# A change to a kernel

A Trainium2 kernel in raw Bass. Each change is traced through the code before it is run; then its result is given, and at the end why.

## The inputs

The reference program's inputs, by name, type and shape:

~~~text
x: float32 [2, 128, 256]
ctx_1024: float32 [2, 2048, 128]
mask_BxS2_bf1: bool [2, 2048]
L0_xattn_Wq: float32 [256, 2048]
L0_xattn_Wk: float32 [128, 1024]
L0_xattn_Wv: float32 [128, 1024]
L0_xattn_Wo: float32 [2048, 256]
L0_attn_W_in: float32 [256, 512]
L0_attn_conv_w: float32 [256, 256, 4]
L0_attn_conv_b: float32 [256]
L0_attn_W_x: float32 [256, 160]
L0_attn_W_dt: float32 [128, 256]
L0_attn_b_dt: float32 [256]
L0_attn_A_log: float32 [256, 16]
L0_attn_D: float32 [256]
L0_attn_W_out: float32 [256, 256]
L0_ffn_w1: float32 [1024, 256]
L0_ffn_w2: float32 [256, 1024]
L1_xattn_Wq: float32 [256, 256]
L1_xattn_bq: float32 [256]
L1_xattn_Wk: float32 [128, 256]
L1_xattn_bk: float32 [256]
L1_xattn_Wv: float32 [128, 256]
L1_xattn_bv: float32 [256]
L1_xattn_Wkv_dca: float32 [128, 512]
L1_xattn_bkv_dca: float32 [512]
L1_xattn_qn_w: float32 [16]
L1_xattn_qn_b: float32 [16]
L1_xattn_kn_w: float32 [16]
L1_xattn_kn_b: float32 [16]
L1_xattn_kn_dca_w: float32 [16]
L1_xattn_kn_dca_b: float32 [16]
L1_xattn_Wo: float32 [256, 256]
L1_xattn_bo: float32 [256]
L1_attn_qkv: float32 [256, 768]
L1_attn_o_proj: float32 [256, 256]
L1_attn_gamma: float32 [256]
L1_attn_beta: float32 [256]
L1_ffn_gate_W_packed: int32 [2048, 128]
L1_ffn_gate_scales: float32 [2048, 8]
L1_ffn_up_W_packed: int32 [2048, 128]
L1_ffn_up_scales: float32 [2048, 8]
L1_ffn_down_W_packed: int32 [256, 1024]
L1_ffn_down_scales: float32 [256, 64]
L2_xattn_Wq: float32 [256, 2048]
L2_xattn_Wk: float32 [128, 1024]
L2_xattn_Wv: float32 [128, 1024]
L2_xattn_Wo: float32 [2048, 256]
L2_attn_q_w: float32 [256, 256]
L2_attn_q_b: float32 [256]
L2_attn_k_w: float32 [256, 256]
L2_attn_k_b: float32 [256]
L2_attn_v_w: float32 [256, 256]
L2_attn_v_b: float32 [256]
L2_attn_o_w: float32 [256, 256]
L2_attn_o_b: float32 [256]
L2_attn_q_norm_gamma: float32 [16]
L2_attn_q_norm_beta: float32 [16]
L2_attn_k_norm_gamma: float32 [16]
L2_attn_k_norm_beta: float32 [16]
L2_ffn_norm_w: float32 [256]
L2_ffn_router_w: float32 [32, 256]
L2_ffn_w1: float32 [32, 256, 256]
L2_ffn_w2: float32 [32, 128, 256]
L2_ffn_sg: float32 [256, 256]
L2_ffn_su: float32 [256, 256]
L2_ffn_sd: float32 [256, 256]
L3_xattn_Wq: float32 [256, 2048]
L3_xattn_Wk: float32 [128, 1024]
L3_xattn_Wv: float32 [128, 1024]
L3_xattn_Wo: float32 [2048, 256]
L3_attn_in_proj_w: float32 [1288, 256]
L3_attn_out_proj_w: float32 [256, 512]
L3_attn_D: float32 [8]
L3_attn_dt_bias: float32 [8]
L3_attn_A_log: float32 [8]
L3_attn_bnorm_w: float32 [128]
L3_attn_cnorm_w: float32 [128]
L3_attn_ln_w: float32 [256]
L3_attn_ln_b: float32 [256]
L3_ffn_gate_w: float32 [8, 256]
L3_ffn_w13: float32 [8, 512, 256]
L3_ffn_w2: float32 [8, 256, 256]
L3_ffn_sw1: float32 [256, 256]
L3_ffn_sw2: float32 [256, 256]
L3_ffn_sw3: float32 [256, 256]
L3_ffn_expert_bias: float32 [8]
~~~

## The kernel

This version passes the check below. Parts that the changes do not touch are left out, as marked.

~~~python
from collections import namedtuple
from contextlib import ExitStack
import numpy as np
import concourse.bass as bass
from concourse import mybir
from concourse.alu_op_type import AluOpType as ALU
ACT = mybir.ActivationFunctionType
AX_X = mybir.AxisListType.X
F32 = mybir.dt.float32
BF16 = mybir.dt.bfloat16
F16 = mybir.dt.float16
I32 = mybir.dt.int32
U8 = mybir.dt.uint8
P = 128
B = 2
D = 256
DC = D // P
T = B * P
# ... lines 19 to 42 left out
def begin(nc, stack, dram):
# ... lines 44 to 48 left out
    k.xn = sb("xn", [P, B, D])
    k.xnT = sb("xnT", [P, DC, T])
    k.ident = sb("ident", [P, P])
# ... lines 52 to 62 left out
    k.mv = sb("mv", [P, B, 2])
    k.std = sb("std", [P, 2, B])
    k.rstd = sb("rstd", [P, 2, B])
# ... lines 66 to 68 left out
    k.ps = stack.enter_context(nc.psum_tensor("ps", [P, 8, 512], F32))
# ... lines 70 to 81 left out
    k.ln = k.xt = 0
    return k
def moments(k, dve, chain, x):
    for b in range(B):
        last = k.nc.vector.bn_stats(k.stats[:, b, :], x[:, b, :])
    chain(last)
    for b in range(B):
        last = k.nc.vector.bn_aggr(k.mv[:, b, :], k.stats[:, b, :])
    chain(last)
def ln_vector(k, dve, x, out, eps, n):
    nc, g = k.nc, k.g
    chain = Chain(dve, g.dve_chain, k.dve_n)
    moments(k, dve, chain, x)
    nc.vector.tensor_scalar(k.rstd[:, 0, :], k.mv[:, :, 1], eps, None, ALU.add).then_inc(g.var_ready, 1)
# ... lines 96 to 104 stand in the diff
    k.nc.scalar.activation(k.std[:, 0, :], k.rstd[:, 0, :], ACT.Sqrt, bias=k.zero[:]).then_inc(k.g.std_ready, 1)
def ln_twice_vector(k, dve, x, once, twice, eps, n):
# ... lines 107 to 109 left out
    nc.vector.tensor_scalar(k.rstd[:, 0, :], k.mv[:, :, 1], eps, None, ALU.add)
    nc.vector.tensor_scalar(k.rstd[:, 1, :], k.mv[:, :, 1], 1.0 + eps, eps * eps, ALU.mult, ALU.add)\
        .then_inc(g.var_ready, 1)
    dve.wait_ge(g.std_ready, n + 1)
    chain(nc.vector.reciprocal(k.rstd[:], k.std[:]))
    for out, which in ((twice, 1), (once, 0)):
# ... lines 116 to 124 stand in the diff
    act.wait_ge(k.g.var_ready, n + 1)
    k.nc.scalar.activation(k.std[:], k.rstd[:], ACT.Sqrt, bias=k.zero[:]).then_inc(k.g.std_ready, 1)
def keep_busy(k, bank, count, data=None):
    for _ in range(count):
# ... lines 129 to 143 stand in the diff
    for name in names:
        src = k.dram[name]
        n = src.shape[1]
        dst = k.arena[slot][:, at:at + n]
        if src.dtype != F32:
            dst = dst.bitcast(src.dtype)
        if dst.dtype == I32:
            sp.dma_start(dst, src).then_inc(k.g.codes_loaded, 16)
        elif src.shape[0] == 8:
            sp.dma_start(dst[0:8, 0:MLP], src[:, 0:MLP]).then_inc(k.g.scale_rows, 16)
            for a in range(8):
                sp.dma_start(dst[16 * a:16 * a + 16, MLP:], src[a, MLP:].partition_broadcast(16)).then_inc(sem, 16)
                k.w_count[slot] += 16
        else:
            sp.dma_start(dst, src[0].partition_broadcast(P) if src.shape[0] == 1 else src).then_inc(sem, 16)
# ... lines 159 to 169 left out
    at, out = 0, []
# ... lines 171 to 199 left out
def xattn_layer(k, name, slot, loaded, stage_loads):
    nc, g = k.nc, k.g
    n = k.ln
    ps = k.ps
# ... lines 204 to 208 left out
    with ExitStack() as stack:
# ... lines 210 to 257 left out
        with nc.Block() as block:
# ... lines 259 to 306 left out
            def _(pe):
                nc.tensor.matmul(OUT, k.ident[:], k.zeros[:], start=True, stop=True, skip_group_check=True)
                still = k.zeros[:].bitcast(F16)[:, 0:512] if opening else None
# ... lines 310 to 316 stand in the diff
                    elif first:
# ... lines 318 to 322 left out
                    for h in range(2):
                        for c in range(DC):
                            last = nc.tensor.matmul(PREP[:, h * T:(h + 1) * T], wq[j][:, h, c, :], k.xnT[:, c, :],
# ... lines 326 to 440 left out
                out_last(1)
            @block.scalar
            def _(act):
                ln_scalar(k, act, n)
                xT_scalar(k, act, k.xnT, 0)
                nc.scalar.activation(unused[:], k.zero[:], ACT.Exp, bias=k.zero[:])
                def q_copy(i, j):
                    act.wait_ge(s.qT_psum, 2 * i + j + 1)
                    nc.scalar.copy(qT[:].rearrange("p h t -> p (h t)"), PREP).then_inc(s.qT_ready, 1)
# ... lines 450 to 461 left out
                def p_high(i, u, half, early):
                    at = slice(half * CTX // 2, (half + 1) * CTX // 2)
# ... lines 464 to 472 left out
                def values_copy(i, h, early):
# ... lines 474 to 476 left out
                    nc.scalar.copy(oh[:], TAIL[h % 2]).then_inc(s.oh_ready, 1)
                def last_copy(part, half):
                    act.wait_ge(s.last_psum, 2 * part + half + 1)
                    act.wait_ge(s.mixed, XH * B - 2)
                    nc.scalar.copy(pt[:, 1, part, half * KT // 2:(half + 1) * KT // 2, :], TURNED[2 * part + half])\
                        .then_inc((s.last_hi, s.last_lo1)[part], 1)
                if opening:
                    act.wait_ge(g.keys_loaded1, 16)
                    nc.scalar.copy(k.ctxT[:, 0, 1, :], raw_context(k, 1)[0]).then_inc(g.keys_high1, 1)
# ... lines 486 to 492 left out
                def values_copy_last(b):
# ... lines 494 to 496 left out
                    nc.scalar.copy(oh[:, at], TAIL[1 - b][:, at]).then_inc(s.oh_ready, 1)
# ... lines 498 to 520 left out
                if opening:
                    for b, (landed, done) in enumerate(((g.values_loaded0, g.values_high0), (g.values_loaded1, g.values_high1))):
                        act.wait_ge(landed, 16)
                        nc.scalar.copy(rows_of(0, b), raw_context(k, b)[1]).then_inc(done, 1)
# ... lines 525 to 542 left out
            def _(pool):
                if opening:
                    constants_pool(k, pool)
                    for b, done in enumerate((g.values_high0, g.values_high1)):
                        pool.wait_ge(done, 1)
                        for half in range(2):
                            at = slice(half * CTX // 2, (half + 1) * CTX // 2)
                            nc.gpsimd.tensor_tensor(rows_of(1, b)[:, at], raw_context(k, b)[1][:, at], rows_of(0, b)[:, at],
                                                    ALU.subtract).then_inc(g.values_low, 1)
# ... lines 552 to 554 left out
            def _(dve):
# ... lines 556 to 567 left out
                def q_low(i, j):
                    dve.wait_ge(s.qk_high, 2 * i + j + 1)
                    nc.vector.scalar_tensor_tensor(qk[:, j, 1, :, :].rearrange("p h t -> p (h t)"), PREP, QUP,
                                                   qk[:, j, 0, :, :].rearrange("p h t -> p (h t)"),
                                                   ALU.mult, ALU.subtract).then_inc(s.qk_ready, 1)
# ... lines 573 to 594 left out
                def p_low(i, u, half, early):
# ... lines 596 to 599 left out
                    nc.vector.scalar_tensor_tensor(pp[:, u % 2, 1, at], sm[:, u % 2, at], rr[:, u % 2:u % 2 + 1],
                                                   pp[:, u % 2, 0, at], ALU.mult, ALU.subtract).then_inc(s.p_low, 1)
# ... lines 602 to 621 left out
                def keys_low(b, half, high):
                    at = slice(half * CTX // 2, (half + 1) * CTX // 2)
                    dve.wait_ge((g.keys_high0, g.keys_high1)[b], high)
                    nc.vector.tensor_tensor(k.ctxT[:, 1, b, at], raw_context(k, b)[0][:, at], k.ctxT[:, 0, b, at],
                                            ALU.subtract).then_inc((g.keys_low0, g.keys_low1)[b], 1)
# ... lines 627 to 677 left out
def mamba_layer(k, name, slot, loaded, stage_loads):
    nc, g, ps, n = k.nc, k.g, k.ps, k.ln
# ... lines 680 to 685 left out
    with ExitStack() as stack:
# ... lines 687 to 715 left out
        with nc.Block() as block:
            @block.sync
            def _(sp):
                stage_loads(sp)
            @block.gpsimd
# ... lines 721 to 727 stand in the diff
                    pool.wait_ge(s.three_ready, i + 1)
                nc.gpsimd.tensor_copy(sel, three[:].rearrange("p (n o) -> p n o", o=1)
# ... lines 730 to 736 left out
                nc.gpsimd.tensor_tensor(split[64:96, 0, :], rest[64:96, :], split[64:96, 1, :], ALU.subtract)                    .then_inc(s.bc_split, 1)
            @block.tensor
            def _(pe):
                for _ in range(14):
# ... lines 741 to 747 stand in the diff
                            last = nc.tensor.matmul(ps[:, m // 2, (m % 2) * T:(m % 2 + 1) * T],
                                                    w_in[:, c, m * P:(m + 1) * P], k.xnT[:, c, :],
# ... lines 750 to 777 left out
                def spread(bank, first, sem):
# ... lines 779 to 804 left out
                for b in range(B):
                    for c in range(DC):
                        nc.tensor.matmul(ps[:, 4 + b, c * P:(c + 1) * P], xs[:, c, b * P:(b + 1) * P], k.ident[:],
                                         start=(c == 0), stop=False, skip_group_check=True)
                for i, (first, end) in enumerate(LAST_STATES):
# ... lines 810 to 819 left out
                                     start=False, stop=True, skip_group_check=True).then_inc(s.out_psum, 1)
            @block.scalar
            def _(act):
                ln_scalar(k, act, n)
                xT_scalar(k, act, k.xnT, 0)
                act.wait_ge(s.a_capped, 1)
                nc.scalar.activation(A[:], A[:], ACT.Exp, bias=k.zero[:]).then_inc(s.a_exp, 1)
                nc.scalar.activation(unused[:], k.zero[:], ACT.Silu, bias=k.zero[:])
                wait_weights(k, act, slot, loaded)
                act.wait_ge(s.xz_psum, 1)
                act.wait_ge(s.pad_zero, 1)
                for c in range(DC):
                    last = nc.scalar.copy(xcp[:, c, :, MK - 1:],
# ... lines 833 to 839 left out
                nc.scalar.copy(dr, ps[:, 3, 0:T]).then_inc(s.dr_ready, 1)
# ... lines 841 to 854 left out
                nc.scalar.copy(flat(sr[:]), ps[:, 1, :]).then_inc(s.gate_ready, 1)
# ... lines 856 to 871 left out
            def _(dve):
# ... lines 873 to 881 left out
                nc.vector.tensor_tensor(rest, ps[0:COPIES, 4, 0:T], split[:, 0, :], ALU.subtract).then_inc(s.bc_high, 1)
# ... lines 883 to 958 left out
def bit_layer(k, name, slot, loaded, stage_loads):
    nc, g, ps, n = k.nc, k.g, k.ps, k.ln
# ... lines 961 to 963 left out
    with ExitStack() as stack:
# ... lines 965 to 982 left out
        with nc.Block() as block:
# ... lines 984 to 1023 left out
            def _(act):
# ... lines 1025 to 1036 left out
                nc.scalar.copy(flat(xqT[:]), psb[:, 1, 0:DC * T]).then_inc(s.xqT_ready, 1)
# ... lines 1038 to 1046 left out
                for b in range(B):
                    act.wait_ge(s.hqT_psum, b + 1)
                    for half in range(2):
                        at = slice(half * FC // 2, (half + 1) * FC // 2)
                        nc.scalar.copy(hqT[:, at, b * P:(b + 1) * P], c3(psb[:, 6 + b, 0:FH], FC)[:, at, :])\
                            .then_inc(s.hqT_ready, 1)
            @block.vector
            def _(dve):
                nc.vector.memset(magic[:, 0:1], MAGIC)
                nc.vector.memset(magic[:, 1:2], -MAGIC)
                ln_vector(k, dve, k.x, k.xn, LN_EPS, n)
# ... lines 1058 to 1061 left out
                def act_scale(j, b, src):
                    chain(nc.vector.tensor_reduce(am[:, j, b:b + 1], src, AX_X, ALU.max, apply_absolute_value=True))
# ... lines 1064 to 1070 stand in the diff
                        .then_inc(s.xq_ready, 1)
                for b in range(B):
# ... lines 1073 to 1087 left out
def causal_layer(k, name, slot, loaded, stage_loads):
    nc, g, ps, n = k.nc, k.g, k.ps, k.ln
    qkv, wo, gamma, beta = pieces(k, slot, (DC * 3 * D, DC * D, DC, DC))
    qkv, wo = c3(qkv, DC), c3(wo, DC)
    with ExitStack() as stack:
# ... lines 1093 to 1106 left out
        with nc.Block() as block:
            @block.sync
            def _(sp):
                stage_loads(sp)
# ... lines 1111 to 1117 stand in the diff
                                                   y[:, b, c * P:(c + 1) * P], k.ident[:])
                last.then_inc(s.yT_psum, 1)
# ... lines 1120 to 1162 left out
            def _(act):
# ... lines 1164 to 1171 left out
                nc.scalar.copy(flat(qkT[:, 1, :, :]), ps[:, 2, :]).then_inc(s.q_ready, 1)
                act.wait_ge(s.v_psum, 1)
                nc.scalar.copy(flat(v[:]), ps[:, 3, :]).then_inc(s.v_ready, 1)
# ... lines 1175 to 1180 left out
                nc.scalar.copy(flat(pT[:]), ps[:, 5, 0:T]).then_inc(s.pT_ready, 1)
                act.wait_ge(s.o_psum, 1)
                nc.scalar.copy(flat(oT[:]), ps[:, 6, :]).then_inc(s.o_ready, 1)
# ... lines 1184 to 1210 left out
def fp4_layer(k, name, slot, loaded, stage_loads):
    nc, g, ps, n = k.nc, k.g, k.ps, k.ln
# ... lines 1213 to 1221 left out
    with ExitStack() as stack:
# ... lines 1223 to 1232 left out
        with nc.Block() as block:
# ... lines 1234 to 1242 left out
                                        pattern=[[-1, P]], channel_multiplier=16).then_inc(s.sel_ready, 1)
            @block.tensor
            def _(pe):
                keep_busy(k, 1, 12)
                xT_tensor(k, pe, k.xn, 0, n, cols=True)
                pe.wait_ge(g.scale_rows, 16)
# ... lines 1249 to 1255 stand in the diff
                for q in range(NG):
# ... lines 1257 to 1260 left out
                    for gu in range(2):
                        for c in range(DC):
                            last = nc.tensor.matmul(ps[:, BANKS[q % RING], gu * T:(gu + 1) * T],
                                                    wgu[:, gu, c, at:at + D - 1:2], k.xnT[:, c, :],
# ... lines 1265 to 1275 left out
            def _(act):
# ... lines 1277 to 1280 left out
                    nc.scalar.mul(ints[:, at:at + width], low, 4097.0).then_inc(s.z_ready, 1)
                act.wait_ge(g.codes_loaded, 16)
                spread(0)
                spread(1)
                xT_scalar(k, act, k.xnT, 0)
                for i in range(2, len(parts)):
                    spread(i)
                for q in range(NG):
                    act.wait_ge(s.g_psum, q + 1)
# ... lines 1290 to 1294 left out
            def _(dve):
                ln_vector(k, dve, k.x, k.xn, LN_EPS, n)
# ... lines 1297 to 1342 left out
NH, HW = 16, 16
# ... lines 1344 to 1349 left out
def heads_layer(k, name, slot, loaded, stage_loads):
    nc, g, ps, n = k.nc, k.g, k.ps, k.ln
    wq, wk, wv, wo, cols, bq, bk, bv, bo = pieces(k, slot, (DC * D,) * 4 + (4,) + (D,) * 4)
    wq, wk, wv, wo = (c3(w, DC) for w in (wq, wk, wv, wo))
    GROUPS = B * NH // 4
    with ExitStack() as stack:
# ... lines 1356 to 1372 left out
        with nc.Block() as block:
            @block.sync
            def _(sp):
                stage_loads(sp)
            @block.tensor
            def _(pe):
                keep_busy(k, 1, 5)
# ... lines 1380 to 1386 stand in the diff
                            last = nc.tensor.matmul(ps[:, 1 + b, j * D:(j + 1) * D], k.xnT[:, c, b * P:(b + 1) * P],
                                                    w[:, c, :], start=(c == 0), stop=(c == DC - 1))
                    last.then_inc(s.q_psum, 1)
                for b in range(B):
                    for c in range(DC):
                        last = nc.tensor.matmul(ps[:, 3, b * D:(b + 1) * D], k.xnT[:, c, b * P:(b + 1) * P],
                                                wv[:, c, :], start=(c == 0), stop=(c == DC - 1))
                last.then_inc(s.v_psum, 1)
                for b in range(B):
# ... lines 1396 to 1398 left out
                    for j in range(2):
                        for c in range(DC):
                            last = nc.tensor.transpose(ps[:, 4 + b, (j * DC + c) * P:(j * DC + c + 1) * P],
                                                       qk[:, b, j, 8 * c:8 * c + 8, :].rearrange("p h d -> p (h d)"),
                                                       k.ident[:])
# ... lines 1404 to 1438 left out
                for c in range(DC):
                    for b in range(B):
                        last = nc.tensor.transpose(ps[:, 4, c * T + b * P:c * T + (b + 1) * P],
                                                   of[:, b, c * P:(c + 1) * P], k.ident[:])
# ... lines 1443 to 1449 left out
                last.then_inc(s.out_psum, 1)
            @block.scalar
            def _(act):
                ln_scalar(k, act, n)
                xT_scalar(k, act, k.xnT, 0)
                for b in range(B):
                    act.wait_ge(s.sub_ready, b + 1)
                    nc.scalar.activation(sq[:, b, :, :], qk[:, b, :, :, :].rearrange("p j h d -> p (j h) d"), ACT.Square,
                                         bias=k.zero[:]).then_inc(s.sq_ready, 1)
# ... lines 1459 to 1461 left out
                def queries(b):
                    act.wait_ge(s.qkT_psum, b + 1)
                    nc.scalar.activation(flat(qT[:, b, :, :]), ps[:, 4 + b, 0:DC * P], ACT.Identity,
                                         bias=cols[:, 2:3], scale=cols[:, 0:1]).then_inc(s.qT_ready, 1)
# ... lines 1466 to 1474 left out
                for u in range(GROUPS):
# ... lines 1476 to 1481 left out
                    nc.scalar.copy(flat(pT[:, u % 2, :, :]), ps[:, 1 + u % 2, :]).then_inc(s.pT_ready, 1)
# ... lines 1483 to 1490 left out
                nc.scalar.copy(flat(oT[:]), ps[:, 4, :]).then_inc(s.oT_ready, 1)
            @block.vector
            def _(dve):
# ... lines 1494 to 1496 left out
                nc.vector.tensor_scalar(hs[:, 0, :], k.hm[:, 0:8], cols[:, 1:2], None, ALU.mult).then_inc(s.h_ready, 1)
                nc.vector.tensor_scalar(hs[:, 1, :], k.hm[:, 0:8], cols[:, 3:4], None, ALU.mult).then_inc(s.h_ready, 1)
                def both(b):
                    return qk[:, b, :, :, :].rearrange("p j h d -> p (j h) d")
                for b in range(B):
# ... lines 1502 to 1509 left out
                    nc.vector.tensor_tensor(both(b), both(b), per_head(mean), ALU.subtract).then_inc(s.sub_ready, 1)
# ... lines 1511 to 1528 left out
                def centre(u):
# ... lines 1530 to 1534 left out
                    nc.vector.tensor_tensor(p[:, u % 2, :, :], sc,
                                            mx[:, u, :].rearrange("p (h a) -> p h a", a=1).broadcast_to([P, 4, P]),
                                            ALU.subtract).then_inc(s.p_cent, 1)
# ... lines 1538 to 1559 left out
def moe_layer(k, name, slot, loaded, stage_loads):
    nc, g, ps, n = k.nc, k.g, k.ps, k.ln
# ... lines 1562 to 1564 left out
    with ExitStack() as stack:
# ... lines 1566 to 1597 left out
        with nc.Block() as block:
# ... lines 1599 to 1609 left out
            def _(pe):
# ... lines 1611 to 1623 left out
                last.then_inc(s.l_psum, 1)
# ... lines 1625 to 1654 left out
            def _(act):
# ... lines 1656 to 1670 left out
                def act_high(e):
# ... lines 1672 to 1674 left out
                    nc.scalar.copy(ap[:, e % 3, 0, :], av[:, e % 3, :]).then_inc(s.a_high, 1)
# ... lines 1676 to 1684 left out
                nc.scalar.copy(flat(hT[:]), ps[:, 0, :]).then_inc(s.hT_ready, 1)
                nc.scalar.copy(flat(hTp[:, 0, :, :]), ps[:, 0, :]).then_inc(s.hT_high, 1)
# ... lines 1687 to 1696 left out
            def _(pool):
                def w2_low(e):
                    pool.wait_ge(s.w2_scaled, e + 1)
                    nc.gpsimd.tensor_tensor(parts[:, e % DEEP, 1, UP:], w2s[:, e % 2, :], parts[:, e % DEEP, 0, UP:], ALU.subtract)\
# ... lines 1701 to 1703 left out
                for e in range(MALL):
                    pool.wait_ge(s.a_high, e + 1)
                    nc.gpsimd.tensor_tensor(ap[:, e % 3, 1, :], av[:, e % 3, :], ap[:, e % 3, 0, :], ALU.subtract)\
# ... lines 1707 to 1709 left out
            @block.vector
            def _(dve):
# ... lines 1712 to 1718 stand in the diff
                                                   parts[:, e % DEEP, 0, 0:UP], ALU.mult, ALU.subtract)\
                        .then_inc(s.w_low, 1)
                for b in range(B):
                    last = nc.vector.tensor_tensor_reduce(h[:, b, :], k.xn[:, b, :], k.xn[:, b, :], 1.0, 0.0,
# ... lines 1723 to 1727 left out
                for b in range(B):
                    last = nc.vector.scalar_tensor_tensor(h[:, b, :], k.xn[:, b, :], ms[:, b:b + 1], norm_w,
# ... lines 1730 to 1733 left out
                nc.vector.tensor_tensor(flat(hTp[:, 1, :, :]), ps[:, 0, :], flat(hTp[:, 0, :, :]), ALU.subtract)\
# ... lines 1735 to 1737 left out
                dve.wait_ge(s.l_psum, 1)
                lg = ps[:, 1, 0:B * ME].rearrange("p (b e) -> p b e", b=B)
                chain(nc.vector.tensor_reduce(mx[:], lg, AX_X, ALU.max))
                nc.vector.tensor_tensor(sc[:], lg, mx[:].rearrange("p (b a) -> p b a", a=1).broadcast_to([P, B, ME]),
                                        ALU.subtract).then_inc(s.l_cent, 1)
                nc.vector.tensor_tensor(k.x[:], k.x[:], k.xn[:], ALU.add).then_inc(s.x_started, 1)
# ... lines 1744 to 1802 left out
LAST = 16
# ... lines 1804 to 1815 left out
def fine_xattn_layer(k, name, slot, loaded, stage_loads):
    nc, g, ps, n = k.nc, k.g, k.ps, k.ln
    wq, wkv, wdca, wo, cols, bq, bkv, bdca, bo, qnw, qnb, knw, knb = pieces(
# ... lines 1819 to 1825 left out
    with ExitStack() as stack:
# ... lines 1827 to 1865 left out
        dst = sb("dst", [B * LAST, 2, NH])
# ... lines 1867 to 1879 left out
        part = sb("part", [P, 4, HW])
# ... lines 1881 to 1885 left out
        def banks(gi):
# ... lines 1887 to 1889 left out
        with nc.Block() as block:
# ... lines 1891 to 1910 left out
            def _(pool):
# ... lines 1912 to 1936 left out
                for gi in range(GROUPS):
# ... lines 1938 to 1945 left out
                    nc.gpsimd.tensor_tensor(mine[:, :, 1, :], knf[:, gi % 2, :, :, :].rearrange("p t h d -> p (t h) d"),
                                            high, ALU.subtract).then_inc(s.k_low, 1)
# ... lines 1948 to 1967 left out
            def s_task(task):
                quarter, pair, which = task // 4, task // 2 % 2, task % 2
# ... lines 1970 to 1972 left out
            def _(pe):
# ... lines 1974 to 1988 left out
                def scores(first, end):
                    for task in range(first, end):
                        G, at, pair, which, bank = s_task(task)
# ... lines 1992 to 2037 left out
                def turn_mixed(G, bank):
                    pe.wait_ge(s.o_copied, G + 1)
                    nc.tensor.transpose(ps[:, bank, 0:P], osb[:], k.ident[:]).then_inc(s.o_psum, 1)
                def turn_out(G, b, cs, bank):
                    pe.wait_ge(s.o_ready, G + 1)
                    for c in cs:
                        last = nc.tensor.transpose(ps[:, bank, c * P:(c + 1) * P], o[:, b, c * P:(c + 1) * P], k.ident[:])
# ... lines 2045 to 2052 left out
                pe.wait_ge(s.b_ready, 1)
                pe.wait_ge(s.set, 1)
                offsets(0)
                offsets(1)
                keep_busy(k, 7, 5)
                xT_tensor(k, pe, k.xn, 4, n)
                for gi in range(GROUPS):
                    if gi == EARLY:
                        pe.wait_ge(s.qT_ready, 1)
                        pe.wait_ge(s.dT_ready, 1)
                        pe.wait_ge(s.q_turned, 16)
                        for p in range(2):
                            pe.wait_ge(turned[p], 16 * GROUPS // 4)
                    if gi >= EARLY:
                        scores(3 * (gi - EARLY), 3 * (gi - EARLY) + 3)
# ... lines 2068 to 2074 stand in the diff
                                                        wq[:, c, :], start=(c == 0), stop=(c == DC - 1))
                        last.then_inc(s.q_psum, 1)
# ... lines 2077 to 2079 left out
                    if gi == 2:
                        pe.wait_ge(s.w_low, 2)
                        pe.wait_ge(s.set, 2)
                        for a, (cp, wpart) in enumerate(PARTS):
# ... lines 2084 to 2086 left out
                    if gi == 7:
                        pe.wait_ge(s.dn_ready, 1)
                        for c in range(DC):
                            last = nc.tensor.transpose(ps[:, 5, c * B * LAST:(c + 1) * B * LAST],
                                                       kvd[:, 0, 8 * c:8 * c + 8, :].rearrange("p h d -> p (h d)"),
                                                       k.ident[0:B * LAST, 0:B * LAST])
# ... lines 2093 to 2174 left out
            def _(act):
# ... lines 2176 to 2178 left out
                def keys_high(gi):
# ... lines 2180 to 2182 left out
                    nc.scalar.copy(kstack[:, gi % 2, :, :, 0, :], knf[:, gi % 2, :, :, :]).then_inc(s.k_high, 1)
                for gi in range(GROUPS):
# ... lines 2185 to 2187 left out
                    nc.scalar.activation(sqt[:, gi % 2, :, :, :], banks(gi)[:, :, :, 0:HW], ACT.Square,
                                         bias=k.zero[:]).then_inc(s.sq_ready, 1)
                    nc.scalar.mul(v_heads[:, FGR * gi:FGR * gi + FGR, :, 0:HW], banks(gi)[:, :, :, HW:], 1.0 / QUP)\
                        .then_inc(s.v_ready, 1)
                    act.wait_ge(s.var_ready, gi + 1)
                    nc.scalar.activation(kst[:, gi % 2, :], kst[:, gi % 2, :], ACT.Sqrt, bias=eps[:, 0:1],
                                         scale=1.0 / HW)\
                        .then_inc(s.std_ready, 1)
                    if gi == 0:
                        xT_scalar(k, act, k.xnT, 4)
                    else:
                        keys_high(gi - 1)
                    if gi == 3:
                        act.wait_ge(s.q_centred, 1)
                        nc.scalar.activation(qsq, q.rearrange("p b h d -> p (b h) d"), ACT.Square, bias=k.zero[:])\
# ... lines 2203 to 2210 left out
                    if gi == 5:
                        act.wait_ge(s.dvar, 1)
                        nc.scalar.activation(dst[:, 1, :], dst[:, 1, :], ACT.Sqrt, bias=eps[0:B * LAST, 1:2], scale=1.0 / HW)\
                            .then_inc(s.dstd, 1)
                    if gi == 8:
                        act.wait_ge(s.q2_ready, 1)
                        act.wait_ge(s.set, 3)
                        nc.scalar.copy(qstack[:, :, 0, :], q2).then_inc(s.q_high, 1)
                    if gi == 9:
                        act.wait_ge(s.dT_psum, 1)
                        nc.scalar.activation(kdT[:].rearrange("p c b y -> p (c b y)"), ps[:, 5, 0:B * DC * LAST], ACT.Identity,
                                             bias=cols[:, 1:2], scale=cols[:, 0:1]).then_inc(s.dT_ready, 1)
                    if gi == 10:
                        act.wait_ge(s.qT_psum, 1)
                        act.wait_ge(s.b_ready, 1)
                        nc.scalar.copy(flat(qT), ps[:, 4, :]).then_inc(s.qT_ready, 1)
# ... lines 2227 to 2229 left out
                def last_turned():
                    act.wait_ge(s.dpT_psum, 1)
                    nc.scalar.copy(pdT.rearrange("p b c q -> p (b c q)"), ps[:, 3, :]).then_inc(s.dpT_ready, 1)
                def last_mixed():
                    act.wait_ge(s.do_psum, 1)
                    nc.scalar.copy(flat(o[:]), ps[:, 3, :]).then_inc(s.do_ready, 1)
# ... lines 2236 to 2247 left out
                def copy_out(which, b, cs, bank):
                    act.wait_ge(s.oT_psum, which + 1)
# ... lines 2250 to 2252 left out
                def copy_mixed(G):
# ... lines 2254 to 2256 left out
                    nc.scalar.copy(osb[:], ps[:, O_BANK[G % 2], 0:P]).then_inc(s.o_copied, 1)
# ... lines 2258 to 2282 left out
            def _(dve):
                wait_weights(k, dve, slot, loaded)
                chain = Chain(dve, g.dve_chain, k.dve_n)
                def centre(j, w):
                    chain(nc.vector.tensor_reduce(wm[:, j, :], w[:, :, 0:HW], AX_X, ALU.add))
                    chain(nc.vector.tensor_scalar(wm[:, j, :], wm[:, j, :], 1.0 / HW, None, ALU.mult))
                    nc.vector.tensor_tensor(w[:, :, 0:HW], w[:, :, 0:HW], per_head(wm[:, j, :]), ALU.subtract)\
# ... lines 2290 to 2294 left out
                nc.vector.scalar_tensor_tensor(wp[:, 1, :], wkv, QUP, wp[:, 0, :], ALU.mult, ALU.subtract)\
                    .then_inc(s.w_low, 1)
                moments(k, dve, chain, k.x)
                nc.vector.tensor_scalar(k.rstd[:, 0, :], k.mv[:, :, 1], LN_EPS, None, ALU.add).then_inc(g.var_ready, 1)
# ... lines 2299 to 2301 left out
                nc.vector.tensor_scalar(bmask, bhigh, k.ident[0:2, 1:2], None, ALU.mult).then_inc(s.b_split, 1)
                dve.wait_ge(s.b_split, 2)
                nc.vector.scalar_tensor_tensor(brow, bkv[0:2, :], QUP, bmask, ALU.mult, ALU.subtract)\
                    .then_inc(s.b_ready, 1)
# ... lines 2306 to 2314 stand in the diff
                                            .rearrange("p t h d -> p (t h) d"), AX_X, ALU.add).then_inc(s.var_ready, 1)
                def scale(gi):
# ... lines 2317 to 2320 left out
                    for t in range(FGR):
                        last = nc.vector.tensor_tensor(knf[:, gi % 2, t, :, :], banks(gi)[:, t, :, 0:HW],
# ... lines 2323 to 2330 left out
                def beside(gi):
# ... lines 2332 to 2336 left out
                    elif gi == 2:
# ... lines 2338 to 2341 left out
                        nc.vector.tensor_tensor(qf, qf, per_head(mean), ALU.subtract).then_inc(s.q_centred, 1)
                    elif gi == 3:
# ... lines 2344 to 2348 left out
                        nc.vector.tensor_tensor(kd, kd, per_head(dst[:, 0, :]), ALU.subtract).then_inc(s.d_centred, 1)
# ... lines 2350 to 2352 left out
                    elif gi == 5:
                        dve.wait_ge(s.d_squared, 1)
                        nc.vector.tensor_reduce(dst[:, 1, :], dsq, AX_X, ALU.add).then_inc(s.dvar, 1)
# ... lines 2356 to 2359 left out
                    elif gi == 6:
                        dve.wait_ge(s.dstd, 1)
                        chain(nc.vector.reciprocal(dst[:, 1, :], dst[:, 1, :]))
                        nc.vector.tensor_tensor(kd, kd, per_head(dst[:, 1, :]), ALU.mult).then_inc(s.dn_ready, 1)
# ... lines 2364 to 2382 left out
                    elif gi == 14:
# ... lines 2384 to 2386 left out
                        nc.vector.tensor_tensor(pd, sc, per_head(dmx[:]), ALU.subtract).then_inc(s.dcent, 1)
# ... lines 2388 to 2392 left out
                def maxima(first, end):
                    for task in range(first, end):
                        G, at, pair, which, bank = s_task(task)
# ... lines 2396 to 2449 left out
def ssd_layer(k, name, slot, loaded, stage_loads):
    nc, g, ps, n = k.nc, k.g, k.ps, k.ln
# ... lines 2452 to 2455 left out
    with ExitStack() as stack:
# ... lines 2457 to 2484 left out
        XT = [ps[:, bank, :].rearrange("p (f t) -> p f t", f=2) for bank in (7, 0)]
        Y = [c3(ps[:, 5 + b, :], FC) for b in range(B)]
        with nc.Block() as block:
# ... lines 2488 to 2490 left out
                turn_experts(k, sp, 1 - slot)
# ... lines 2492 to 2498 stand in the diff
                                                   u[:, b, c * P:(c + 1) * P], k.ident[:])
# ... lines 2500 to 2564 left out
            def _(act):
# ... lines 2566 to 2576 left out
                for b in range(B):
                    act.wait_ge(s.x_psum, b + 1)
                    nc.scalar.copy(xv[:, b, :], ps[:, 3 + b, :]).then_inc(s.x_ready, 1)
# ... lines 2580 to 2678 left out
FE, FTOP = 8, 2
# ... lines 2680 to 2700 left out
    at = SPARE + (e - 1 if e < 4 else e - 4) * WE // 2
# ... lines 2702 to 2734 left out
        last = nc.vector.tensor_tensor(y[j], y[j], r[j], ALU.subtract)
# ... lines 2736 to 2740 left out
def experts_pool(k, pool, w, first):
# ... lines 2742 to 2744 left out
    for e in range(first, first + FE // 2):
# ... lines 2746 to 2759 left out
        shared = e % 4 == 3
# ... lines 2761 to 2779 left out
def fp8_layer(k, name, slot, loaded, stage_loads):
    nc, g, ps, n = k.nc, k.g, k.ps, k.ln
    sw1, sw3, sw2, gate_w, ebias = pieces(k, slot, (DC * D,) * 3 + (DC * FE, FE))
    sw1, sw3, sw2, gate_w = (c3(w, DC) for w in (sw1, sw3, sw2, gate_w))
    wT = k.turned.rearrange("p e (r c) q -> p e r c q", c=DC)
    with ExitStack() as stack:
        def sb(nm, shape, dt=F32):
            return stack.enter_context(nc.sbuf_tensor(f"{name}_{nm}", shape, dt))
        s = semaphores(nc, stack, name, "l_psum l_sig m_ready diag_ready sgu_psum ssilu sh_ready shT_psum shT_ready "
# ... lines 2789 to 2822 left out
        with nc.Block() as block:
            @block.sync
            def _(sp):
                stage_loads(sp)
            @block.tensor
            def _(pe):
                keep_busy(k, 7, 5)
# ... lines 2830 to 2836 stand in the diff
                                                gate_w[:, c, :], start=(c == 0), stop=(c == DC - 1))
                last.then_inc(s.l_psum, 1)
                for j, sw in enumerate((sw1, sw3)):
                    for b in range(B):
                        for c in range(DC):
                            last = nc.tensor.matmul(ps[:, 4 + j, b * D:(b + 1) * D], k.xnT[:, c, b * P:(b + 1) * P],
                                                    sw[:, c, :], start=(c == 0), stop=(c == DC - 1))
                last.then_inc(s.sgu_psum, 1)
                def spread(i, q):
                    j, b, c, half = piece_of(i)
                    if i >= 27:
                        pe.wait_ge(s.pieces_act, 24 + (i - 25) // 2 + (i - 25) % 2)
# ... lines 2849 to 2911 left out
                    down(j, 1)
            @block.scalar
            def _(act):
                ln_scalar(k, act, n)
                xT_scalar(k, act, k.xnT, 0)
                act.wait_ge(s.l_psum, 1)
                nc.scalar.activation(sc[:].rearrange("p b e -> p (b e)"), ps[:, 1, 0:B * FE], ACT.Sigmoid,
                                     bias=k.zero[:]).then_inc(s.l_sig, 1)
                def diagonals(j):
# ... lines 2921 to 2926 left out
                act.wait_ge(s.sgu_psum, 1)
                nc.scalar.activation(flat(silu[:, 0, :, :]), ps[:, 4, :], ACT.Silu, bias=k.zero[:]).then_inc(s.ssilu, 1)
                def copy_piece(i):
                    act.wait_ge(s.pieces, i + 1)
                    nc.scalar.copy(piece_to(i), piece_bank(i)).then_inc(s.pieces_act, 1)
# ... lines 2932 to 2941 left out
                nc.scalar.copy(flat(hT[:]), ps[:, 7, :]).then_inc(s.shT_ready, 1)
# ... lines 2943 to 2950 left out
                        copy_piece(i)
# ... lines 2952 to 2958 stand in the diff
                    return ap.rearrange("p b (n k) -> p b n k", k=BLK)
# ... lines 2960 to 2967 left out
                def rounded(out, j):
# ... lines 2969 to 2972 left out
                    chain(nc.vector.tensor_tensor(yf, yf, rf, ALU.subtract))
                    return nc.vector.scalar_tensor_tensor(blocks(out), blocks(y[:]), -E4M3_TOP, each(ex[:, j, :, :]),
                                                          ALU.max, ALU.mult)
                nc.vector.tensor_reduce(xmax[:], blocks(k.xn[:]), AX_X, ALU.max, apply_absolute_value=True)
# ... lines 2977 to 3058 left out
    at = ARENA - 2 * B * CTX + b * CTX
# ... lines 3060 to 3062 left out
def setup_block(k):
    nc, g = k.nc, k.g
    with nc.Block() as block:
# ... lines 3066 to 3072 left out
        def _(pool):
            nc.gpsimd.memset(k.ident[:], 0.0).then_inc(g.const_zero, 1)
# ... lines 3075 to 3080 left out
            nc.gpsimd.tensor_copy(k.identh[:], k.ident[:]).then_inc(g.const_copied, 1)
            pool.wait_ge(g.const_copied, 1)
            pool.wait_ge(g.const_ones, 2)
def constants_pool(k, pool):
# ... lines 3085 to 3089 left out
    nc.gpsimd.tensor_copy(k.identb[:], k.ident[:]).then_inc(g.const_copied, 1)
# ... lines 3091 to 3129 left out
        for at, (build, name, _) in enumerate(plan):
# ... lines 3131 to 3147 left out
def lay_out(a):
# ... lines 3149 to 3175 left out
    both = [np.concatenate([rows(w1[e]), w2[e]], axis=1) for e in range(ME)]
# ... lines 3177 to 3191 left out
    cols = [np.tile(L("L1_xattn_" + w), 8).reshape(P, 1) for w in ("kn_dca_w", "kn_dca_b")]
# ... lines 3193 to 3198 left out
def kernel(**inputs):
# ... lines 3200 to 3204 left out
    for n, a in laid.items():
        a = np.ascontiguousarray(a)
        arrays[f"in_{n}"] = a
        dram[n] = nc.dram_tensor(f"in_{n}", a.shape, mybir.dt.from_np(a.dtype), kind="ExternalInput").ap()
# ... lines 3209 to 3212 left out
~~~

## The check

Each version is built for the chip and then run in the instruction-level simulator with its race detector on. The run must end, and the outputs must be finite and agree with the reference within bounds. A version can fail by a data race, a semaphore race, a deadlock, NaN or inf, wrong values, a read of memory that it has not written, or a refusal by the build. The simulator fills memory that was never written with NaN and refuses most reads of bytes that still belong to an earlier tile.

## Change 1, to the kernel above

~~~diff
--- before.py
+++ after.py
@@ -96,9 +96,8 @@
     dve.wait_ge(g.std_ready, n + 1)
     chain(nc.vector.reciprocal(k.rstd[:, 0, :], k.std[:, 0, :]))
     for b in range(B):
-        last = nc.vector.tensor_scalar(out[:, b, :], x[:, b, :], k.mv[:, b, 0:1], k.rstd[:, 0, b:b + 1],
-                                       ALU.subtract, ALU.mult)
-    last.then_inc(g.xn_ready, 1)
+        nc.vector.tensor_scalar(out[:, b, :], x[:, b, :], k.mv[:, b, 0:1], k.rstd[:, 0, b:b + 1],
+                                ALU.subtract, ALU.mult).then_inc(g.xn_ready, 1)
     k.dve_n = chain.n
 def ln_scalar(k, act, n):
     act.wait_ge(k.g.var_ready, n + 1)
@@ -116,9 +115,9 @@
         for b in range(B):
             last = nc.vector.tensor_scalar(out[:, b, :], x[:, b, :], k.mv[:, b, 0:1], k.rstd[:, which, b:b + 1],
                                            ALU.subtract, ALU.mult)
-        if which:
-            last.then_inc(g.xn_ready, 1)
-        else:
+            if which:
+                last.then_inc(g.xn_ready, 1)
+        if not which:
             chain(last)
     k.dve_n = chain.n
 def ln_twice_scalar(k, act, n):
@@ -129,15 +128,18 @@
         k.nc.tensor.matmul(k.ps[:, bank, :], k.identh[:], k.ctxT[:, 0, 0, 0:512] if data is None else data,
                            start=True, stop=True)
 def xT_tensor(k, pe, src, bank, n, cols=None):
-    pe.wait_ge(k.g.xn_ready, n + 1)
-    for c in range(DC):
-        for b in range(B):
+    for b in range(B):
+        pe.wait_ge(k.g.xn_ready, B * n + b + 1)
+        for c in range(DC):
             part = src[:, b, c * P:(c + 1) * P] if cols is None else src[:, b, c:D:DC]
             last = k.nc.tensor.transpose(k.ps[:, bank, c * T + b * P:c * T + (b + 1) * P], part, k.ident[:])
-    last.then_inc(k.g.xnT_psum, 1)
+        last.then_inc(k.g.xnT_psum, 1)
 def xT_scalar(k, act, dst, bank):
-    act.wait_ge(k.g.xnT_psum, k.xt + 1)
-    k.nc.scalar.copy(dst.rearrange("p c t -> p (c t)"), k.ps[:, bank, :]).then_inc(k.g.xnT_ready, 1)
+    for b in range(B):
+        at = slice(b * P, (b + 1) * P)
+        act.wait_ge(k.g.xnT_psum, B * k.xt + b + 1)
+        k.nc.scalar.copy(dst[:, :, at], k.ps[:, bank, :].rearrange("p (c t) -> p c t", c=DC)[:, :, at])\
+            .then_inc(k.g.xnT_ready, 1)
 def load(k, sp, slot, names):
     sem = (k.g.w_loaded0, k.g.w_loaded1)[slot]
     at = 0
@@ -310,7 +312,7 @@
                 keep_busy(k, 1, 3 if opening else 4, still)
                 xT_tensor(k, pe, k.xn, 0, n)
                 keep_busy(k, 1, 5, still)
-                pe.wait_ge(g.xnT_ready, k.xt + 1)
+                pe.wait_ge(g.xnT_ready, B * k.xt + B)
                 def q_project(i, j, first):
                     if first and opening:
                         pe.wait_ge((g.first_w0, g.first_w1)[j], 16)
@@ -721,7 +723,7 @@
             def _(pool):
                 nc.gpsimd.memset(xcp[:], 0.0).then_inc(s.pad_zero, 1)
                 pool.wait_ge(s.pad_zero, 1)
-                pool.wait_ge(g.xn_ready, n + 1)
+                pool.wait_ge(g.xn_ready, B * n + B)
                 for i in range(3):
                     nc.gpsimd.tensor_copy(three[32 * i:32 * i + 32, :], k.identb[32 * i:32 * i + 32, 32 * i:32 * i + 32])\
                         .then_inc(s.three_ready, 1)
@@ -741,7 +743,7 @@
                     nc.tensor.matmul(ps[:, 5, :], k.identh[:], k.ctxT[:, 0, 0, 0:512], start=True, stop=True)
                 xT_tensor(k, pe, k.xn, 0, n)
                 wait_weights(k, pe, slot, loaded)
-                pe.wait_ge(g.xnT_ready, k.xt + 1)
+                pe.wait_ge(g.xnT_ready, B * k.xt + B)
                 def into(first, end):
                     for m in range(first, end):
                         for c in range(DC):
@@ -1064,7 +1066,7 @@
                     chain(nc.vector.tensor_scalar(am[:, j, b:b + 1], am[:, j, b:b + 1], QEPS, 1.0 / 127.0,
                                                   ALU.max, ALU.mult))
                     chain(nc.vector.reciprocal(asc[:, j, b:b + 1], am[:, j, b:b + 1]))
-                dve.wait_ge(g.xn_ready, n + 1)
+                dve.wait_ge(g.xn_ready, B * n + B)
                 for b in range(B):
                     act_scale(0, b, k.xn[:, b, :])
                     quantised(nc, chain, xq[:, b, :], tmp[:, b * D:(b + 1) * D], k.xn[:, b, :], asc[:, 0, b:b + 1])\
@@ -1111,7 +1113,7 @@
             @block.tensor
             def _(pe):
                 keep_busy(k, 1, 13)
-                pe.wait_ge(g.xn_ready, n + 1)
+                pe.wait_ge(g.xn_ready, B * n + B)
                 for c in range(DC):
                     for b in range(B):
                         last = nc.tensor.transpose(ps[:, 0, c * T + b * P:c * T + (b + 1) * P],
@@ -1249,7 +1251,7 @@
                 pe.wait_ge(s.sel_ready, 1)
                 for i in range(4):
                     if i == 3:
-                        pe.wait_ge(g.xnT_ready, k.xt + 1)
+                        pe.wait_ge(g.xnT_ready, B * k.xt + B)
                     nc.tensor.matmul(ps[:, SPREAD[i], :], sel[:], scales[0:8, scale_at[i]:scale_at[i] + FIRST],
                                      start=True, stop=True).then_inc(s.sc_ready, 1)
                 keep_busy(k, 1, 2)
@@ -1380,7 +1382,7 @@
                 xT_tensor(k, pe, k.xn, 0, n)
                 keep_busy(k, 1, 2)
                 wait_weights(k, pe, slot, loaded)
-                pe.wait_ge(g.xnT_ready, k.xt + 1)
+                pe.wait_ge(g.xnT_ready, B * k.xt + B)
                 for b in range(B):
                     for j, w in enumerate((wq, wk)):
                         for c in range(DC):
@@ -1712,7 +1714,7 @@
                 ln_vector(k, dve, k.x, k.xn, LN_EPS, n)
                 chain = Chain(dve, g.dve_chain, k.dve_n)
                 wait_weights(k, dve, slot, loaded)
-                dve.wait_ge(g.xn_ready, n + 1)
+                dve.wait_ge(g.xn_ready, B * n + B)
                 def w_low(e):
                     dve.wait_ge(s.w_high, e + 1)
                     nc.vector.scalar_tensor_tensor(parts[:, e % DEEP, 1, 0:UP], ring[:, e % RING, 0:UP], QUP,
@@ -2068,7 +2070,7 @@
                     else:
                         keep_busy(k, 6, 3)
                     if gi == 1:
-                        pe.wait_ge(g.xnT_ready, k.xt + 1)
+                        pe.wait_ge(g.xnT_ready, B * k.xt + B)
                         for b in range(B):
                             for c in range(DC):
                                 last = nc.tensor.matmul(ps[:, 7, b * D:(b + 1) * D], k.xnT[:, c, b * P:(b + 1) * P],
@@ -2306,9 +2308,8 @@
                 dve.wait_ge(g.std_ready, n + 1)
                 chain(nc.vector.reciprocal(k.rstd[:, 0, :], k.std[:, 0, :]))
                 for b in range(B):
-                    last = nc.vector.tensor_scalar(k.xn[:, b, :], k.x[:, b, :], k.mv[:, b, 0:1], k.rstd[:, 0, b:b + 1],
-                                                   ALU.subtract, ALU.mult)
-                last.then_inc(g.xn_ready, 1)
+                    nc.vector.tensor_scalar(k.xn[:, b, :], k.x[:, b, :], k.mv[:, b, 0:1], k.rstd[:, 0, b:b + 1],
+                                            ALU.subtract, ALU.mult).then_inc(g.xn_ready, 1)
                 def variance(gi):
                     dve.wait_ge(s.sq_ready, gi + 1)
                     nc.vector.tensor_reduce(kst[:, gi % 2, :], sqt[:, gi % 2, :, :, :]
@@ -2492,7 +2493,7 @@
             @block.tensor
             def _(pe):
                 keep_busy(k, 7, 13)
-                pe.wait_ge(g.xn_ready, n + 1)
+                pe.wait_ge(g.xn_ready, B * n + B)
                 for c in range(DC):
                     for b in range(B):
                         last = nc.tensor.transpose(ps[:, 0, c * T + b * P:c * T + (b + 1) * P],
@@ -2830,7 +2831,7 @@
                 xT_tensor(k, pe, k.xn, 0, n)
                 keep_busy(k, 7, 3)
                 wait_weights(k, pe, slot, loaded)
-                pe.wait_ge(g.xnT_ready, k.xt + 1)
+                pe.wait_ge(g.xnT_ready, B * k.xt + B)
                 for b in range(B):
                     for c in range(DC):
                         last = nc.tensor.matmul(ps[:, 1, b * FE:(b + 1) * FE], k.xnT[:, c, b * P:(b + 1) * P],
@@ -2952,7 +2953,7 @@
             @block.vector
             def _(dve):
                 ln_vector(k, dve, k.x, k.xn, LN_EPS, n)
-                dve.wait_ge(g.xn_ready, n + 1)
+                dve.wait_ge(g.xn_ready, B * n + B)
                 chain = Chain(dve, g.dve_chain, k.dve_n)
                 wait_weights(k, dve, slot, loaded)
                 def blocks(ap):
~~~

### Trace

1. Hunks in order.
- @96: `ln_vector` now puts `.then_inc(g.xn_ready, 1)` on each of the B=2 `tensor_scalar` writes of `out[:, b, :]`.
- @116: `ln_twice_vector` increments `xn_ready` per b when `which` is 1, and chains only when it is 0.
- @129: `xT_tensor` makes b the outer loop, waits `B * n + b + 1`, and increments `xnT_psum` per b. `xT_scalar` makes two copies of half the columns of `k.ps[:, bank, :]` into `dst[:, :, at]`, with two increments of `xnT_ready`.
- @310, @741, @1249, @1380, @2068, @2830: PE waits on `xnT_ready` become `B * k.xt + B`.
- @721 (Pool), @1064, @1712, @2952 (DVE), @1111, @2492 (PE): waits on `xn_ready` become `B * n + B`.
- @2306: the inlined normalisation of `fine_xattn_layer` gets per-b increments.

2. Count of `xn_ready`. Each layer with a norm used to add 1 and now adds 2. With n=0, b=0 gives 1 and b=1 gives 2; with n=3, 7 and 8. `xT_tensor` waits `2n+1` and then `2n+2`. Full waits are `2n+2`: 2 for n=0, 8 for n=3. All three printed producers (`ln_vector`, the `which` pass of `ln_twice_vector`, and the fine layer) give two. The lines that advance `k.ln` are left out; the base `B * n` holds if each norm advances it by one, which the old `n + 1` also required. The counts agree.

3. Can an `xn_ready` wait be met by the wrong increment? Both increments come from DVE instructions on one queue. The Trainium skill's PSUM page calls the VectorE queue strict FIFO. The first increment therefore belongs to b=0 and the second to b=1. Value `2n+1` means that `xn[:, 0, :]` has been written, and the PE reads only `src[:, 0, ...]` after it. Closed by `pe.wait_ge(k.g.xn_ready, B * n + b + 1)`.

4. `ln_twice_vector`: the order is `((twice, 1), (once, 0))`. The first trip increments at b=0 and b=1. The second trip leaves `last` at b=1 of `once` and reaches `chain(last)` through `if not which:`. The chain is taken once, as before. The first trip's outputs were not chained before either, so no chained edge is lost.

5. Count of `xnT_psum` and `xnT_ready`. For `k.xt`=0, the PE brings `xnT_psum` to 1 after b=0 and to 2 after b=1. ACT waits 1 and then 2, and its copies raise `xnT_ready` to 1 and then 2. The PE consumers wait 2. For `k.xt`=4, ACT waits 9 and 10, and the consumers wait 10. The increment of `k.xt` is in a left-out line. The base agrees with one step per transpose layer.

6. Addresses. For b=0 the PE writes columns 0:128 (c=0) and 256:384 (c=1) of the bank. For b=1 it writes 128:256 and 384:512. ACT's view is `rearrange("p (c t) -> p c t", c=DC)[:, :, at]`, shape [128, 2, 128]; for b=0 it covers columns 0:128 and 256:384. `dst[:, :, at]` has the same shape in `k.xnT` [128, 2, 256]. Shapes and bytes match, every column of `xnT` is written, and the fp32 operands are legal for ACT. The `cols` form reads `src[:, b, c:D:DC]`, 128 elements, as before.

7. Is a partly built bank disturbed by the second batch's transposes? Each transpose overwrites its own 128 columns. A cleared `has_written` bit does not clear data, and nothing accumulates in this bank during this step. The values already written for b=0 remain.

8. What orders ACT's first copy against the PE's second pair of transposes? Write out both streams for the xattn layer, bank 0, with `k.xt`=0 and n=0:
- PE: wait `xn_ready` >= 1; transpose to 0:128; transpose to 256:384 with `xnT_psum` -> 1; wait `xn_ready` >= 2; transpose to 128:256; transpose to 384:512 with `xnT_psum` -> 2.
- ACT: wait `xnT_psum` >= 1; copy from bank 0 columns 0:128 and 256:384, `xnT_ready` -> 1; wait `xnT_psum` >= 2; copy the rest.

The PE's second pair waits only on `xn_ready`, which DVE raises without regard to ACT's copy. ACT's first copy waits only on value 1, which the PE raises before its second pair. No semaphore path leads from ACT's first copy to the PE's second pair, or the other way. `xnT_ready` is awaited by the PE only after `xT_tensor` and `keep_busy`.

9. Do disjoint columns excuse this? The PSUM page states that a bank in a partition is one RAM. TensorE writing while ScalarE reads the same bank and quadrant raises `PSUM_COLLISION`, also at disjoint columns, and colliding reads return wrong data. Both accesses span partitions 0 to 127, so all four quadrants are shared. The accesses name different bytes but the same bank.

10. Could timing keep them apart? DVE begins b=1 directly after b=0. While the PE transposes b=0, DVE normalises b=1, so `xn_ready` reaches 2 at about the time `xnT_psum` reaches 1. ACT's copy streams 256 elements behind a fixed latency (172 cycles plus 256 for a PSUM source on the skill's errata table), several hundred nanoseconds, during which the PE issues its second pair. Overlap is the normal case, and even without it nothing orders the pair.

11. Did the old code have this pair? One `last.then_inc(k.g.xnT_psum, 1)` followed all four transposes, and ACT's single copy waited for it. PE writes and the ACT read in the bank were ordered. The early hand-over is what opens the conflict.

12. Other sites. `xT_tensor` uses bank 0 in the xattn, mamba, fp4, heads and fp8 layers, and bank 4 in the fine layer; each has the same pair. In the printed lines `keep_busy` after it writes bank 1, 5, 6 or 7, not the transposed bank. The causal and ssd layers transpose with their own loops, wait for `B * n + B` and signal once, so their bank 0 is unaffected. In fp4 the third spread waits `B * k.xt + B`, after both copies.

13. The remaining waits. In mamba Pool waits `B * n + B`, and the DVE waits in the bit, moe and fp8 layers are satisfied by DVE's own earlier increments, so none blocks. No cycle arises: DVE waits for neither `xnT_psum` nor `xnT_ready` in the printed lines before it normalises.

14. Weighing. Counts, shapes and values hold, and neither a deadlock nor a semaphore race appears. The one fault is the unordered PE write and ACT read of one PSUM bank, met in the first layer that calls `xT_tensor`. The doubt is whether the detector judges by bank or by bytes; the check counts a bank conflict as a data race, so a data race is the forecast.

Verdict before the run: it fails with a data race (chance of passing: 13 in 100).

### Result

The version failed with a data race.

~~~text
PsumBankConflict: PSUM bank conflict (core 0): Activation READ(ps) and the earlier PE WRITE(ps) both use PSUM bank 0, partitions 0-31, and nothing orders them: the earlier instruction is PE instruction #8 and engine Activation is only synchronized with PE instructions through #6.
Prior Instruction I-307 :  PE Matmult out=[dt.float32@ps_set+384:[[4096, 128], [1, 128]]] in=[dt.float32@ident_set:[[128, 128], [1, 128]], dt.float32@xn_set+384:[[512, 128], [1, 128]]] start_tensor_calc=True stop_tensor_calc=True is_transpose=True tile_size=(128, 128) tile_position=(0, 0)  update:S[g_xnT_psum]++1
Current Instruction I-1749 : ACT TensorCopy wait:S[g_xnT_psum]>=1 out=[dt.float32@xnT_set:[[512, 128], [256, 2], [1, 128]]] in=[dt.float32@ps_set:[[4096, 128], [256, 2], [1, 128]]]  update:S[g_xnT_ready]++1
~~~

## Trying a fix

Steps 8 and 9 found this: I-307, writing `ps` from column 384, is the second batch's last transpose, PE #8; I-1749 waits only for `xnT_psum` >= 1, through PE #6. A repair that keeps both batches in one bank must order that copy against those transposes, without blocking PE where ACT copies late.

~~~diff
--- before.py
+++ after.py
@@ -128,15 +128,17 @@
         k.nc.tensor.matmul(k.ps[:, bank, :], k.identh[:], k.ctxT[:, 0, 0, 0:512] if data is None else data,
                            start=True, stop=True)
-def xT_tensor(k, pe, src, bank, n, cols=None):
+def xT_tensor(k, pe, src, bank, n, cols=None, early=True):
     for b in range(B):
         pe.wait_ge(k.g.xn_ready, B * n + b + 1)
+        if early and b:
+            pe.wait_ge(k.g.xnT_ready, B * k.xt + b)
         for c in range(DC):
             part = src[:, b, c * P:(c + 1) * P] if cols is None else src[:, b, c:D:DC]
             last = k.nc.tensor.transpose(k.ps[:, bank, c * T + b * P:c * T + (b + 1) * P], part, k.ident[:])
         last.then_inc(k.g.xnT_psum, 1)
-def xT_scalar(k, act, dst, bank):
+def xT_scalar(k, act, dst, bank, early=True):
     for b in range(B):
         at = slice(b * P, (b + 1) * P)
-        act.wait_ge(k.g.xnT_psum, B * k.xt + b + 1)
+        act.wait_ge(k.g.xnT_psum, B * k.xt + (b + 1 if early else B))
         k.nc.scalar.copy(dst[:, :, at], k.ps[:, bank, :].rearrange("p (c t) -> p c t", c=DC)[:, :, at])\
             .then_inc(k.g.xnT_ready, 1)
@@ -1247,5 +1249,5 @@
             def _(pe):
                 keep_busy(k, 1, 12)
-                xT_tensor(k, pe, k.xn, 0, n, cols=True)
+                xT_tensor(k, pe, k.xn, 0, n, cols=True, early=False)
                 pe.wait_ge(g.scale_rows, 16)
                 pe.wait_ge(s.sel_ready, 1)
@@ -1285,5 +1287,5 @@
                 spread(0)
                 spread(1)
-                xT_scalar(k, act, k.xnT, 0)
+                xT_scalar(k, act, k.xnT, 0, early=False)
                 for i in range(2, len(parts)):
                     spread(i)
@@ -2058,5 +2060,5 @@
                 offsets(1)
                 keep_busy(k, 7, 5)
-                xT_tensor(k, pe, k.xn, 4, n)
+                xT_tensor(k, pe, k.xn, 4, n, early=False)
                 for gi in range(GROUPS):
                     if gi == EARLY:
@@ -2197,5 +2199,5 @@
                         .then_inc(s.std_ready, 1)
                     if gi == 0:
-                        xT_scalar(k, act, k.xnT, 4)
+                        xT_scalar(k, act, k.xnT, 4, early=False)
                     else:
                         keys_high(gi - 1)
~~~

With `early`, PE's second pair waits for ACT's first copy, so bank accesses alternate. The new risk is a deadlock where ACT, before `xT_scalar`, waits for PE work that follows PE's new wait, and a stalled PE where ACT only reaches `xT_scalar` late. fp4 spreads codes first; there and in the fine layer ACT waits for both batches instead, and inside `xT_tensor` PE never waits for it. The other printed ACT streams run only `ln_scalar` before it. Increment totals stay unchanged. A hidden fault in left-out lines remains possible, but a pass is likely. Chance of passing: 86 in 100.

The patched version passed the check.

The pass bears out the order that the two changed waits supply, PE's where `early` holds and ACT's in the two exceptions: the patch cures the fault and keeps both copies. It gives up the overlap of PE's second pair with ACT's first copy; in the fp4 and fine layers ACT copies only after all four transposes. That the fine layer would block otherwise is a guess at left-out lines, and no run tested those two exceptions alone. The patched version was not run on a chip.

## Why change 1 failed

The rule that decides the case is in the Trainium skill's PSUM page and in the message: ordering is judged by bank and quadrant, so disjoint columns do not excuse the pair. Before the change one increment after all four transposes protected the shared bank.

On a chip the harm comes where the two accesses overlap: the page reports `PSUM_COLLISION`, and colliding reads mostly return wrong data.

The trace in hindsight. The trace's forecast was right, and by the right cause. Steps 8 and 9 decided it; step 11 named what had protected the old code.

Step 12 has two slips. "the third spread waits" is false: `if i == 3` in `range(4)` is the fourth trip. "`keep_busy` after it writes bank 1, 5, 6 or 7" is false for 5: the printed calls after `xT_tensor` use 1, 6 and 7, and mamba's bank 5 matmuls are a direct loop before it.

Step 10's "Overlap is the normal case" is a timing guess that no run shows. Steps 2 and 5 rest on left-out lines that advance `k.ln` and `k.xt`; the patched version's pass agrees with them. Step 12's claim that the ssd layer signals once also rests on a left-out line.

The first result settles step 14's doubt: the detector judges by bank.

To carry over. When a hand-over through PSUM between two engines is split into parts that signal early, check whether one engine still accesses a bank and quadrant that the other is already using, reads included; such a pair needs an order, and separate columns do not replace it.
